# A change to a kernel

A Trainium2 kernel in raw Bass. Each change is traced through the code before it is run; then its result is given, and at the end why.

## The inputs

From the reference program:

~~~python
kernel_name = 'mk_gnn_resnorm_d4_gnn_r8_927f0b'
~~~

The reference program's inputs, by name, type and shape:

~~~text
x: float32 [12500, 64]
src: int32 [200000]
dst: int32 [200000]
edge_attr_64: float32 [200000, 64]
L0_gnn_W: float32 [64, 256]
L0_gnn_att_src: float32 [4, 64]
L0_gnn_att_dst: float32 [4, 64]
L0_gnn_bias: float32 [256]
L0_gnn_Wl: float32 [256, 64]
L0_gnn_bl: float32 [64]
L2_gnn_We_w: float32 [64, 64]
L2_gnn_We_b: float32 [64]
L2_gnn_eps: float32 [1, 1]
L2_gnn_W1: float32 [64, 128]
L2_gnn_b1: float32 [128]
L2_gnn_W2: float32 [128, 64]
L2_gnn_b2: float32 [64]
L3_gnn_Wl1: float32 [128, 64]
L3_gnn_bl1: float32 [128]
L3_gnn_Wr1: float32 [128, 64]
L3_gnn_Wl2: float32 [32, 128]
L3_gnn_bl2: float32 [32]
L3_gnn_Wr2: float32 [32, 128]
L3_gnn_Wl3: float32 [128, 32]
L3_gnn_bl3: float32 [128]
L3_gnn_Wr3: float32 [128, 32]
L3_gnn_Wl4: float32 [64, 128]
L3_gnn_bl4: float32 [64]
L3_gnn_Wr4: float32 [64, 128]
~~~

## The kernel

This version passes the check below. Parts that the changes do not touch are left out, as marked.

~~~python
import math
from contextlib import ExitStack
import concourse.bass as bass
from concourse import mybir
F32 = mybir.dt.float32
BF16 = mybir.dt.bfloat16
F16 = mybir.dt.float16
I16 = mybir.dt.int16
I32 = mybir.dt.int32
ALU = mybir.AluOpType
ACT = mybir.ActivationFunctionType
X_AXIS = mybir.AxisListType.X
P = 128
N_NODES = 12500
N_EDGES = 200000
D = 64
H = 4
HID = 128
LAT = 32
TILES = -(-N_NODES // P)
TAIL = N_NODES - (TILES - 1) * P
NPAD = TILES * P
C = 4
GE = P * C
SLOTS = 8
ROUNDS = -(-N_EDGES // (GE * SLOTS))
GROUPS = ROUNDS * SLOTS
FULL_GROUPS = N_EDGES // GE
EDGE_TAIL_P = (N_EDGES - FULL_GROUPS * GE) // C
TB = 7
BLOCKS = TILES // TB
HALF = TB * P // 2
NEG_SLOPE = 0.2
SCORE_RANGE = 16.0
FAR = -3e38
LN_EPS = 1e-5
GATW = H * D + H + 1
GAT_ROW = D + H
PAIRS = BLOCKS // 2
KT = 49
STEPS = KT // TB
CHUNK = 8
CHUNKS = KT * P // CHUNK
PER_TILE = P // CHUNK
WIDE_ROW = TILES * CHUNK
COLS = GROUPS * C
ROUND_COLS = SLOTS * C
TURN_SHARE = (1 << 16) // TB + 1
PIECES = [14, 14, 14, 7] * 2
PIECE_AT = [sum(PIECES[:j]) for j in range(len(PIECES))]
SRC_HALF = TILES // 2
UNIT = (TILES + 1) * LAT
assert STEPS * TB == KT and 2 * STEPS == BLOCKS and sum(PIECES) == TILES and WIDE_ROW % 2 == 0
assert PAIRS * 2 * TB == TILES and SLOTS % 4 == 0 and SLOTS & (SLOTS - 1) == 0 and (N_EDGES - FULL_GROUPS * GE) % C == 0
class Chain:
    def __init__(self, eng, sem):
        self.eng, self.sem, self.base, self.it, self.per, self.n = eng, sem, 0, 0, 0, 0
    def loop(self, it, per):
        if self.per == 0:
            self.base += self.n
        self.it, self.per, self.n = it, per, 0
    def __call__(self, ins):
        self.n += 1
        ins.then_inc(self.sem, 1)
        self.eng.wait_ge(self.sem, (self.base + self.n) if self.per == 0 else self.it * self.per + (self.base + self.n))
    def start(self, it, per):
        self.base, self.it, self.per, self.n = per, it, per, 0
    def close(self, trips):
        assert self.n == self.per, (self.n, self.per)
        self.base += trips * self.per
        self.it, self.per, self.n = 0, 0, 0
def build(nc, x, edge_attr, src_r, dst_r, dst_b, src_c, dst_c, w, out):
    ctx = ExitStack()
    with ctx:
        def sb(name, shape, dt=F32):
            return ctx.enter_context(nc.sbuf_tensor(name, shape, dt))
        def sem(name):
            return ctx.enter_context(nc.semaphore(name))
# ... lines 79 to 87 left out
        slots_free = {parts: sem(f"slots_free_{parts}") for parts in (1, 3)}
        gathered = {parts: [sem(f"gathered_{parts}_{s}") for s in range(SLOTS)] for parts in (1, 3)}
        for ps in passes:
            dt = F32 if ps["parts"] == 1 else BF16
            ps["table"] = nc.dram_tensor(f"table_{ps['name']}", (NPAD, ps["row"]), dt, kind="Internal").ap()
# ... lines 93 to 97 left out
            else:
                ps["nodes"] = nc.dram_tensor(f"nodes_{ps['name']}", (P, TILES * ps["row"]), BF16, kind="Internal").ap()
        counts = nc.dram_tensor("counts", (KT, P, TILES * P), BF16, kind="Internal").ap()
        ranges = nc.dram_tensor("ranges", (P, TB * 2), I32, kind="Internal").ap()
        STORING = ["gat", "gine", "sage1", "sage2", "sage3"]
# ... lines 103 to 105 left out
        step_sem = {key: sem(key) for key in step_users}
        def block_count(key, name, b):
            return b + (step_users[key].index(name) * BLOCKS + 1)
        tables_before, xp_before, stored = [], [], PAIRS
        for k, ps in enumerate(passes):
# ... lines 111 to 126 left out
        idx_loaded = [sem(f"idx_loaded_{s}") for s in range(SLOTS)]
# ... lines 128 to 150 left out
        X = sb("X", [P, TILES, D])
        ARENA = sb("ARENA", [P, 33602])
        taken = [0]
        def arena(cols, shape=None, dt=F32, at=None):
            if at is None:
                at, taken[0] = taken[0], taken[0] + cols
            assert at + cols <= 33602
            ap = ARENA[:, at:at + cols]
            return ap if dt is F32 else ap.bitcast(dt)
        ACC = arena(TILES * GATW)
        DEG = sb("DEG", [P, TILES])
        RDEG = sb("RDEG", [P, TILES])
        DST = sb("DST", [P, (GROUPS + 1) * C])
        NODE = sb("NODE", [P, TILES])
        TBASE = sb("TBASE", [P, TILES])
        COL = sb("COL", [P, P])
        BEHIND = sb("BEHIND", [P, 1])
        IDENT = sb("IDENT", [P, P])
        ZEROS = sb("ZEROS", [P, GATW], BF16)
        ZERO = ZEROS[:, 0:P]
        SPAN = sb("SPAN", [P, GROUPS + 1, 2], I32)
        SCHED = sb("SCHED", [P, BLOCKS + 2], I32)
        idx = sb("idx", [P, SLOTS, C], I32)
# ... lines 174 to 179 left out
        ONE = sb("ONE", [P, 1])
# ... lines 181 to 185 left out
        VALS = arena(TILES * 3 * H, dt=BF16).rearrange("p (t q k) -> p t q k", t=TILES, q=3)
        ASRC = arena(TILES * 2 * H).rearrange("p (t k) -> p t k", t=TILES)
        WSELF = arena(TILES * H).rearrange("p (t h) -> p t h", t=TILES)
        XP_AT, RING_AT, SLOTS_AT, INDEX_AT = 4 * UNIT, 4 * UNIT + 9408, 4 * UNIT + 9408 + 6272, 4 * UNIT + 9408 + 6272 + 4096
        XP_flat = arena(9408, dt=BF16, at=XP_AT)
        RING = arena(6272, dt=BF16, at=RING_AT).rearrange("p (b v) -> p b v", b=TILES)
        SRC16 = arena((COLS + ROUND_COLS) // 2, dt=I16, at=INDEX_AT)
        taken[0] = 0
        STAGE = arena(TILES * P, dt=BF16)
        MARKS = arena(8 * 512, dt=BF16)
# ... lines 196 to 198 left out
        KEY, AKEY = KEY_pad[:, 0:COLS], AKEY_pad[:, 0:COLS]
        BASES = arena(CHUNKS)
        RANGES = arena(P * TB * 2, dt=I32)
        dst_raw, src_raw, src_rows = arena(COLS, dt=I32), arena(COLS, dt=I32), arena(COLS, dt=I32)
        ends = arena(2 * COLS).rearrange("p (a j) -> p a j", a=2)
        FIRSTS, UPTO = arena(TB), arena(TB)
# ... lines 205 to 209 left out
        DSUM = sb("DSUM", [P, 2, 2 * D])
        MOST = sb("MOST", [P, 2])
        FLAG = sb("FLAG", [P, 1])
        HOTS = sb("HOTS", [P, 2])
        HOTS_I = sb("HOTS_I", [P, 2], I32)
        LASTS = sb("LASTS", [P, BLOCKS])
        TARGETS = sb("TARGETS", [P, STEPS + 1])
        INFO = sb("INFO", [P, 2], I32)
        GAINS = sb("GAINS", [P, STEPS], I32)
        rangev = sb("rangev", [P, 2 * H])
        WIDE = sb("WIDE", [P, 1], I32)
# ... lines 221 to 223 left out
        for k, ps in enumerate(passes):
# ... lines 225 to 244 left out
        def early(rows, cols):
            at = used[0]
            used[0] += cols
            return ACC[0:rows, at:at + cols]
        TOP = early(P, TILES * H).rearrange("p (t h) -> p t h", t=TILES)
# ... lines 250 to 252 left out
        W = early(D, H * D)
# ... lines 254 to 256 left out
        BD = early(P, 2 * P).rearrange("p (a k) -> p a k", a=2)
# ... lines 258 to 265 left out
        MST = sb("MST", [P, 2, D])
        CV = sb("CV", [P, D])
# ... lines 268 to 271 left out
        W2 = sb("W2", [P, D])
        b2 = sb("b2", [P, D])
        S1, S2 = sb("S1", [P, HID]), sb("S2", [HID, 2 * LAT])
        S3, S4 = sb("S3", [2 * LAT, HID]), sb("S4", [HID, 2 * D])
        sb1, sb2 = sb("sb1", [P, 1]), sb("sb2", [P, LAT])
        sb3, sb4 = sb("sb3", [P, 1]), sb("sb4", [P, D])
        hid = bigT[:, TB * P:2 * TB * P]
        def psum(name, cols):
            return ctx.enter_context(nc.psum_tensor(name, [P, cols], F32))
        ps_turn = psum("ps_turn", 2048)
        ps_hid = ps_turn[:, 0:1024]
        ps_dense = [ps_turn[:, 1024:1536], ps_turn[:, 1536:2048]]
        ps_out = psum("ps_out", 1024)
        ps_pair = psum("ps_pair", 1024)
        ps_agg = ps_pair[:, 0:512]
        ps_sums = [ps_out[:, 0:512], ps_agg[:, :], ps_out[:, 512:1024]]
        ps_exp_all = ps_pair[:, 512:1024]
        ps_gat = ps_exp_all[:, 64:64 + TB * D]
        ps_exp = ps_exp_all[:, 0:C * 2 * H].rearrange("p (c k) -> p c k", c=C)
        def units(lo, cols):
            return ARENA[:, lo * UNIT:lo * UNIT + (TILES + 1) * cols].rearrange("p (t k) -> p t k", k=cols)
        acc_of = [ACC[:, :].rearrange("p (t k) -> p t k", k=GATW)] + [
            units({"dev": 0, "gine": 0, "sage1": 0, "sage2": 3, "sage3": 1, "sage4": 0}[ps["name"]], ps["n"]) for ps in passes[1:]]
        Q2, Z, Q4 = units(2, LAT), units(0, LAT), units(2, D)
        const_loads = [
# ... lines 297 to 319 left out
        N_CONST = 16 * len(const_loads)
        block = ctx.enter_context(nc.Block())
        def upper_halves(ap):
            dims = ["a", "b", "c", "d"][:len(ap.shape) - 1]
            lead = " ".join(dims[:-1] + [""]) if len(dims) > 1 else ""
            last = dims[-1]
            axes = f"p {lead}"
            return ap.bitcast(BF16).rearrange(f"{axes}({last} two) -> {axes}{last} two", two=2)[(slice(None),) * len(ap.shape) + (1,)]
        def parts_of(n):
            return big[:, 0:n], big[:, TB * 2 * D:TB * 2 * D + n], tmp_flat[:, 2 * TB * D:2 * TB * D + n]
        def wide(eng):
            return eng.value_load(WIDE[0:1, 0:1], min_val=0, max_val=1)
        def settle(eng):
            eng.sem_inc(waits_passed, 1)
        def load_span(eng, regs, g):
            eng.reg_load(regs, SPAN[0:1, bass.ds(g, 1), :].rearrange("p a b -> p (a b)"))
        def load_spans(eng, spans, s, g):
            if s % 4 == 0:
                for q in range(2):
                    eng.reg_mov(spans[5][q], spans[3][q])
                eng.reg_load([reg for pair in spans[0:5] for reg in pair], SPAN[0:1, bass.ds(g, 5), :].rearrange("p a b -> p (a b)"))
        def this_span(eng, spans, s):
            return span(eng, spans[s % 4])
        def next_span(eng, spans, s):
            return span(eng, spans[s % 4 + 1])
        def last_span(eng, spans, s):
            return span(eng, spans[s % 4 - 1 if s % 4 else 5])
        def span(eng, regs):
            return (eng.snap(regs[0], min_val=0, max_val=TILES - 1), eng.snap(regs[1], min_val=1, max_val=TILES))
        def pieces_before(k, j):
            halves = len(PIECES) // 2
            return sum({"dev": 2 * KT if j < halves else 0}.get(p["name"], KT) for p in passes[1:k] if p["parts"] == 3)
        def units_before(k):
            return sum((4 if p["name"] == "dev" else 2) * KT for p in passes[1:k] if p["parts"] == 3)
        def pieces_of(k, half):
            both = range(len(PIECES))
            if passes[k]["name"] == "dev":
                return both[2 * half:2 * half + 2]
            return both[half * len(PIECES) // 2:(half + 1) * len(PIECES) // 2]
        def load_four(eng, spans, s, g):
            if s % 4 == 0:
                eng.reg_load([reg for pair in spans[0:4] for reg in pair], SPAN[0:1, bass.ds(g, 4), :].rearrange("p a b -> p (a b)"))
            return span(eng, spans[s % 4])
        def turn_registers(eng, name):
            return [eng.alloc_register(f"{name}_{q}") for q in ("turn_gain", "turn_share", "turn_base", "turn_first", "turn_upto")]
        def begin_turns(eng, turns):
            eng.reg_mov(turns[4], 0)
        def begin_step(eng, turns, b):
            gain, share, base, _, upto = turns
            eng.reg_load([gain], GAINS[0:1, bass.ds(b, 1)])
            eng.reg_mov(share, 0)
            eng.reg_mov(base, upto)
        def cold_rounds(eng, turns, r0, cold_round):
            gain, share, base, first, upto = turns
            eng.reg_mov(first, upto)
            eng.reg_add(share, share, gain)
            eng.reg_alu(upto, share, 16, ALU.arith_shift_right)
            eng.reg_add(upto, upto, base)
            first, upto = eng.snap(first, min_val=0, max_val=ROUNDS), eng.snap(upto, min_val=0, max_val=ROUNDS)
            with eng.If(first < upto):
                with eng.Fori(first, upto) as l:
                    cold_round(nc.s_assert_within(l + r0, 0, ROUNDS - 1, skip_runtime_bounds_check_because="upto <= ROUNDS - r0"))
# ... lines 382 to 397 left out
        def late_half(eng, b, late):
            with eng.If(b > 0):
                late(nc.s_assert_within(b - 1, 0, BLOCKS - 1, skip_runtime_bounds_check_because="b > 0"))
        @block.sync
        def _(sp):
            for dst, src in const_loads:
                sp.dma_start(dst, src).then_inc(loaded, 16)
            def feed(k):
                ps = passes[k]
                order = full_order[k]
                def load_dst(s, g):
                    sp.wait_ge(dstb_free, g + 1)
                    sp.dma_start(dstb[:, s % 2, :], dst_b[bass.ds(g, 1), :].rearrange("a e -> (a e)").partition_broadcast(P)).then_inc(dstb_loaded[s % 2], 16)
                def one(i, s, edges):
                    g = i * SLOTS + s
                    sp.wait_ge(ps["slots_free"], g + (order * GROUPS + 1))
                    sp.dma_start(idx[:, s, :], src_r[:, bass.ds(g * C, C)]).then_inc(idx_loaded[s], 16)
                    if ps["name"] == "gat":
                        load_dst(s + 1, g + 1)
                    if ps["name"] == "gine":
                        if not edges:
                            sp.sem_inc(edges_loaded[s], 16)
                        else:
                            sp.dma_start(ps["buf"][0:edges, s, :, D:2 * D],
                                         edge_attr[bass.ds(g * GE, edges * C), :].rearrange("(p c) d -> p c d", c=C)).then_inc(edges_loaded[s], 16)
                if ps["name"] == "gat":
                    load_dst(0, 0)
                if ps["name"] != "gine":
                    with sp.Fori(0, ROUNDS) as i:
                        for s in range(SLOTS):
                            one(i, s, P)
                else:
                    with sp.Fori(0, ROUNDS - 1) as i:
                        for s in range(SLOTS):
                            one(i, s, P)
                    for s in range(SLOTS):
                        g = (ROUNDS - 1) * SLOTS + s
                        one(ROUNDS - 1, s, P if g < FULL_GROUPS else EDGE_TAIL_P if g == FULL_GROUPS else 0)
            def build_sync(sp):
                sp.wait_ge(arena_open, 1)
                sp.dma_start(dst_raw, dst_c).then_inc(raw_loaded, 16)
                sp.dma_start(src_raw, src_c).then_inc(raw_loaded, 16)
                sp.dma_start(src_rows, src_r).then_inc(raw_loaded, 16)
                sp.wait_ge(ranges_in, 1)
                sp.dma_start(ranges, range_ends_i.rearrange("p m a -> p (m a)")).then_inc(ranges_stored, 16)
# ... lines 443 to 456 left out
            def load_piece(j, t, before):
                sp.wait_ge(piece_used[j], t + (before + 1))
                settle(sp)
                return lambda at: sp.dma_start(RING[:, PIECE_AT[j]:PIECE_AT[j] + PIECES[j], :],
                                               counts[bass.ds(t, 1), :, at * P:(at + PIECES[j]) * P].rearrange("a p (b v) -> p (a b) v", b=PIECES[j])
                                               ).then_inc(piece_loaded[j], 16)
# ... lines 463 to 480 left out
                def load_nodes(e, c):
                    sp.wait_ge(table_done, e * (16 * per) + 16 * (before + per))
                    settle(sp)
                    sp.dma_start(XP_flat[:, bass.ds(c * (TB * row), TB * row)], ps["nodes"][:, bass.ds(c * (TB * row), TB * row)]).then_inc(xp_loaded, 16)
# ... lines 485 to 501 left out
            with sp.If(wide(sp) > 0):
                with sp.Fori(0, GROUPS) as g:
                    sp.wait_ge(max_free, g + 1)
                    sp.dma_start(idx[:, 0, :], src_r[:, bass.ds(g * C, C)]).then_inc(max_loaded, 16)
                    sp.dma_start(dstb[:, 0, :], dst_b[bass.ds(g, 1), :].rearrange("a e -> (a e)").partition_broadcast(P)).then_inc(max_loaded, 16)
            feed(0)
# ... lines 508 to 514 left out
        def _(pool):
            pool.iota(COL[:, :], [[1, P]], base=0, channel_multiplier=0, allow_small_or_imprecise_dtypes=True).then_inc(consts_ready, 1)
            pool.iota(TBASE[:, :], [[P, TILES]], base=0, channel_multiplier=0, allow_small_or_imprecise_dtypes=True).then_inc(consts_ready, 1)
            pool.iota(NODE[:, :], [[P, TILES]], base=0, channel_multiplier=1, allow_small_or_imprecise_dtypes=True).then_inc(consts_ready, 1)
            pool.iota(BEHIND[:, :], [[1, 1]], base=TB, channel_multiplier=TB, allow_small_or_imprecise_dtypes=True).then_inc(consts_ready, 1)
            pool.memset(IDENT[:, :], 0.0).then_inc(consts_ready, 1)
            pool.wait_ge(consts_ready, 5)
            pool.affine_select(out=IDENT[:, :], in_=IDENT[:, :], compare_op=ALU.not_equal, fill=1.0, base=0,
                               pattern=[[-1, P]], channel_multiplier=1).then_inc(consts_ready, 1)
            pool.wait_ge(span_in, 1)
            pool.iota(big[:, 0:GROUPS], [[1, GROUPS]], base=0, channel_multiplier=0, allow_small_or_imprecise_dtypes=True).then_inc(group_numbers, 1)
            pool.partition_all_reduce(extreme[:, :, :].rearrange("p a g -> p (a g)"), extreme[:, :, :].rearrange("p a g -> p (a g)"),
                                      P, bass.bass_isa.ReduceOp.max).then_inc(span_red, 1)
# ... lines 528 to 531 left out
            with pool.If(wide(pool) > 0):
                with pool.Fori(0, GROUPS) as g:
                    pool.wait_ge(max_loaded, g * 32 + 32)
                    settle(pool)
                    for c in range(C):
                        pool.indirect_dma_start(passes[0]["buf"][:, 0, c, :], None, passes[0]["table"][:, :],
                                                bass.IndirectOffsetOnAxis(idx[:, 0, c:c + 1], 0)).then_inc(max_gathered, 16)
            def gather(ps, s):
                for c in range(C):
                    pool.indirect_dma_start(ps["buf"][:, s, c, 0:ps["row"]], None, ps["table"][:, :],
                                            bass.IndirectOffsetOnAxis(idx[:, s, c:c + 1], 0)).then_inc(ps["gathered"][s], 16)
            def gather_all(k):
                ps, order = passes[k], full_order[k]
                pool.wait_ge(table_done, 16 * tables_before[k])
                with pool.Fori(0, ROUNDS) as i:
                    for s in range(SLOTS):
                        pool.wait_ge(ps["slots_free"], i * SLOTS + (order * GROUPS + s + 1))
                        pool.wait_ge(idx_loaded[s], i * 16 + (order * ROUNDS * 16 + 16))
                        settle(pool)
                        gather(ps, s)
            def gather_cold(k):
                ps = passes[k]
                pool.wait_ge(table_done, 16 * tables_before[k])
                with pool.Fori(0, pool.value_load(INFO[0:1, 1:2], min_val=1, max_val=ROUNDS)) as i:
                    for s in range(SLOTS):
                        pool.reg_add(taken_slots, taken_slots, 1)
                        pool.wait_ge(ps["slots_free"], pool.snap(taken_slots, min_val=1, max_val=8 * GROUPS))
                        settle(pool)
                        gather(ps, s)
                pool.reg_add(taken_slots, taken_slots, SLOTS - 1)
            def build_pool():
                pool.wait_ge(arena_open, 1)
                pool.iota(spare[0], [[1, COLS]], base=0, channel_multiplier=0, allow_small_or_imprecise_dtypes=True).then_inc(build_numbers, 1)
                pool.iota(iota_f, [[1, WIDE_ROW]], base=0, channel_multiplier=0, allow_small_or_imprecise_dtypes=True).then_inc(build_numbers, 1)
                pool.iota(BASES, [[WIDE_ROW, CHUNKS]], base=0, channel_multiplier=0, allow_small_or_imprecise_dtypes=True).then_inc(build_numbers, 1)
                pool.iota(FIRSTS, [[CHUNK, TB]], base=0, channel_multiplier=CHUNK * TB, allow_small_or_imprecise_dtypes=True).then_inc(build_numbers, 1)
                pool.wait_ge(ends_in, 1)
                pool.partition_all_reduce(ends.rearrange("p a j -> p (a j)"), ends.rearrange("p a j -> p (a j)"),
                                          P, bass.bass_isa.ReduceOp.max).then_inc(ends_red, 1)
                pool.wait_ge(most_in, 1)
                pool.partition_all_reduce(MOST[:, :], MOST[:, :], P, bass.bass_isa.ReduceOp.max).then_inc(most_red, 1)
# ... lines 573 to 582 left out
        def node_tensor(pe, k, b):
            ps = passes[k]
            if ps["name"] in ("dev", "sage2", "sage4"):
                return
            pe.wait_ge(step_sem["stack_ready"], block_count("stack_ready", ps["name"], b))
            settle(pe)
            if ps["name"] == "gat":
                for j in range(2 * TB):
                    last = pe.transpose(ps_turn[:, j * P:(j + 1) * P], big[:, j * P:(j + 1) * P], IDENT[:, :])
                last.then_inc(step_sem["turned"], 1)
                return
            kdim = 2 * LAT if ps["name"] == "sage3" else 2 * D
            for j in range(TB):
                last = pe.transpose(ps_turn[0:kdim, j * P:(j + 1) * P], big[:, j * kdim:(j + 1) * kdim], IDENT[:, :])
            last.then_inc(step_sem["turned"], 1)
            wa = {"gine": W1S, "sage1": S1, "sage3": S3}[ps["name"]]
            wb = {"gine": W2, "sage1": S2, "sage3": S4}[ps["name"]]
            m = {"gine": D, "sage1": 2 * LAT, "sage3": 2 * D}[ps["name"]]
            pe.wait_ge(step_sem["copied"], block_count("copied", ps["name"], b))
            for q in range(2):
                last = pe.matmul(ps_hid[:, 512 * q:512 * q + HALF], wa[:, :], bigT[0:kdim, q * HALF:(q + 1) * HALF], start=True, stop=True)
            last.then_inc(step_sem["hidden"], 1)
            pe.wait_ge(step_sem["relued"], block_count("relued", ps["name"], b))
            for j in range(TB):
                last = pe.matmul(ps_out[:, j * m:(j + 1) * m], hid[:, j * P:(j + 1) * P], wb[:, :], start=True, stop=True)
            last.then_inc(step_sem["product"], 1)
        def gat_product(pe, b):
            pe.wait_ge(step_sem["copied"], block_count("copied", "gat", b))
            settle(pe)
            pe.wait_ge(product_read, b + 1)
            settle(pe)
            for j in range(TB):
                for q in range(2):
                    last = pe.matmul(ps_gat[:, j * D:(j + 1) * D], bigT[:, (2 * j + q) * P:(2 * j + q + 1) * P], MST[:, q, :],
                                     start=(q == 0), stop=(q == 1))
            last.then_inc(step_sem["product"], 1)
        @block.tensor
        def _(pe):
# ... lines 621 to 640 left out
            pe.wait_ge(prep_done, 3)
            pe.matmul(ps_agg[:, 0:P], biasb[:, 0, :], IDENT[:, :], start=True, stop=True).then_inc(prep_t, 1)
            with pe.Fori(0, PAIRS) as b:
                pe.wait_ge(score_in, b + 1)
                settle(pe)
                for q in range(2):
                    for j in range(TB):
                        last = pe.transpose(ps_turn[0:D, q * 1024 + j * P:q * 1024 + (j + 1) * P],
                                            big[:, (q * TB + j) * D:(q * TB + j + 1) * D], IDENT[:, :])
                    last.then_inc(score_t, 1)
                for q in range(2):
                    pe.wait_ge(score_c, b * 2 + (q + 1))
                    for j in range(q * TB, (q + 1) * TB):
                        last = pe.matmul(ps_out[:, j * 2 * H:(j + 1) * 2 * H], bigT[0:D, j * P:(j + 1) * P], Wa[:, :], start=True, stop=True)
                last.then_inc(score_mm, 1)
            def pass_tensor(k):
                ps = passes[k]
                gat = ps["name"] == "gat"
                n, parts, buf = ps["n"], ps["parts"], ps["buf"]
                hots = [onehot[0], onehot[1], onehot_rest] if parts == 1 else [onehot_h[0], onehot_h[1], onehot_rest_h]
                def aggregate(hot, s, done):
                    sums = ps_sums[hot]
                    if gat:
                        upper = upper_halves([*(onehots[:, q, :] for q in range(2)), onehot_rest_flat][hot])
                        for c in range(C):
                            for q in range(3):
                                pe.matmul(sums[:, H * D:H * D + (H if q else H + 1)], upper[:, c * P:(c + 1) * P],
                                          upper_halves(wparts[:, s % 2, c, q, 0:H if q else H + 1]),
# ... lines 669 to 679 left out
                def further_tile(prev):
                    pe.reg_add(rest, rest, 1)
                    count = pe.snap(rest, min_val=1, max_val=GROUPS * TILES)
                    pe.wait_ge(ps["rest_hot"], count)
                    settle(pe)
                    pe.wait_ge(ps["rest_acc"], count)
                    settle(pe)
                    aggregate(2, prev, ps["rest_agg"])
                def second_tile(prev, lo, hi):
                    with pe.If(lo + 1 < hi):
                        further_tile(prev)
                def further_tiles(prev, lo, hi):
                    with pe.If(lo + 2 < hi):
                        with pe.Fori(lo + 2, hi) as t:
                            further_tile(prev)
                def expand(g, lo, hi):
                    pe.wait_ge(logit_ready, g + 1)
                    pe.matmul(ps_exp_all[:, 0:C * 2 * H], ZERO[:, :], ZERO[:, 0:C * 2 * H], start=True, stop=False)
                    with pe.Fori(lo, hi) as t:
                        pe.reg_add(spread, spread, 1)
                        pe.wait_ge(nodehot_ready, pe.snap(spread, min_val=1, max_val=GROUPS * TILES))
                        for c in range(C):
                            for q in range(3):
                                last = pe.matmul(ps_exp[:, c, :], nodehot[:, c * P:(c + 1) * P],
                                                 VALS[:, bass.ds(t, 1), q, :].rearrange("p a k -> p (a k)"),
                                                 start=False, stop=False)
                        last.then_inc(expand_done, 1)
                    pe.matmul(ps_exp_all[:, 0:C * 2 * H], ZERO[:, :], ZERO[:, 0:C * 2 * H],
                              start=False, stop=True).then_inc(expand_open, 1)
                def one_round(i):
                    for s in range(SLOTS):
                        g = i * SLOTS + s
                        load_spans(pe, spans, s, g)
                        last = (s - 1) % SLOTS, *last_span(pe, spans, s)
                        second_tile(*last)
                        if gat:
                            expand(g + 1, *next_span(pe, spans, s))
                        further_tiles(*last)
                        if gat:
                            pe.wait_ge(messages_ready, g * 2 + 2)
                            settle(pe)
                            pe.wait_ge(ps["first_hot"], g + 2)
                        else:
                            pe.wait_ge(ps["gathered"][s], i * (16 * C) + (full_order[k] * ROUNDS + 1) * 16 * C)
                        settle(pe)
                        if ps["name"] == "gine":
                            pe.wait_ge(edges_loaded[s], i * 16 + 16)
                            settle(pe)
                        if not gat:
                            pe.wait_ge(ps["first_hot"], g + 1)
                            settle(pe)
                            pe.wait_ge(ps["first_acc"], g + 1)
# ... lines 732 to 734 left out
                    pe.reg_mov(reg, value)
                pe.wait_ge(pass_open, full_order[k] + 1)
                if gat:
                    pe.reg_mov(spread, 0)
                    pe.sem_inc(expand_done, 1)
                    load_span(pe, spans[0], 0)
                    expand(0, *span(pe, spans[0]))
                pe.matmul(ps_agg[:, 0:n], ZERO[:, :], ZEROS[:, 0:n], start=True, stop=True).then_inc(ps["first_agg"], 1)
                def dense(b, late=None):
                    if late:
                        late()
                    node_tensor(pe, k, b)
                def finish():
                    second_tile(SLOTS - 1, *span(pe, spans[3]))
                    further_tiles(SLOTS - 1, *span(pe, spans[3]))
                sweep(pe, one_round, finish, dense,
                      (lambda b: gat_product(pe, b)) if gat else None)
            def build_tensor():
                half, more = pe.alloc_register("pe_half"), pe.alloc_register("pe_more")
                bounds = [pe.alloc_register(f"pe_bound{q}") for q in range(8)]
                pe.reg_mov(half, 0)
                pe.reg_mov(more, 0)
                pe.wait_ge(ranges_loaded, 16)
                def count(c, marks, opens, closes):
                    for q in range(2):
                        at = (c % 2) * 1024 + q * 512
                        last = pe.matmul(ps_turn[:, at:at + WIDE_ROW // 2], marks[:, 0:P], marks[:, P + q * (WIDE_ROW // 2):P + (q + 1) * (WIDE_ROW // 2)],
                                         start=opens, stop=closes)
                    return last
                with pe.Fori(0, CHUNKS // 4) as i:
                    pe.reg_load(bounds, RANGES[0:1, bass.ds(i * 8, 8)])
                    for c in range(4):
# ... lines 767 to 783 left out
                        settle(pe)
                        count(c, MARKS[:, at + 1024:at + 2048], False, True).then_inc(chunk_done, 1)
            seen, turn, bank = pe.alloc_register("pe_pair"), pe.alloc_register("pe_turn"), pe.alloc_register("pe_bank")
            arrived = pe.alloc_register("pe_arrived")
            turns = turn_registers(pe, "pe")
            def dense_unit(k, t, u, srcs):
                ps = passes[k]
                n = 3 * ps["n"]
                XP = XP_flat[:, 0:srcs * n].rearrange("p (b w) -> p b w", b=srcs)
# ... lines 793 to 803 left out
            def pass_dense(k):
                ps = passes[k]
                n, buf, row = ps["n"], ps["buf"], ps["row"]
                dev = ps["name"] == "dev"
                def cold_round(r):
                    pe.reg_add(arrived, arrived, 16 * C)
                    for s in range(SLOTS):
                        lo, hi = load_four(pe, spans, s, r * SLOTS + s)
                        pe.wait_ge(ps["gathered"][s], pe.snap(arrived, min_val=1, max_val=len(passes) * ROUNDS * 16 * C))
                        settle(pe)
                        with pe.Fori(lo, hi) as t:
                            pe.reg_add(seen, seen, 1)
                            count = pe.snap(seen, min_val=1, max_val=len(passes) * GROUPS * TILES)
                            pe.wait_ge(pair_hot, count)
                            settle(pe)
                            pe.wait_ge(pair_acc, count)
                            settle(pe)
                            hot = onehot_ring[:, bass.ds(pe.snap(turn, min_val=0, max_val=1024), GE)]
                            sums = ps_pair[:, bass.ds(pe.snap(bank, min_val=0, max_val=512), n)]
                            for c in range(C):
                                for q in range(3):
                                    last = pe.matmul(sums, hot[:, c * P:(c + 1) * P], buf[:, s, c, q * n:(q + 1) * n],
                                                     start=(c == 0 and q == 0), stop=(c == C - 1 and q == 2))
                            last.then_inc(pair_agg, 1)
                            pe.reg_alu(turn, turn, 1024, ALU.bitwise_xor)
                            pe.reg_alu(bank, bank, 512, ALU.bitwise_xor)
# ... lines 830 to 875 left out
        def _(act):
# ... lines 877 to 897 left out
            def node_scalar(k, b, blk):
                ps = passes[k]
                name = ps["name"]
                if name in ("gine", "sage1", "sage3"):
                    kdim = 2 * LAT if name == "sage3" else 2 * D
                    bias = {"gine": b1, "sage1": sb1, "sage3": sb3}[name]
                    act.wait_ge(step_sem["turned"], block_count("turned", ps["name"], b))
                    act.activation(bigT[0:kdim, 0:TB * P], ps_turn[0:kdim, 0:TB * P], ACT.Copy).then_inc(step_sem["copied"], 1)
                    act.wait_ge(step_sem["hidden"], block_count("hidden", ps["name"], b))
                    act.activation(hid.rearrange("p (q n) -> p q n", q=2),
                                   ps_hid.rearrange("p (q n) -> p q n", q=2)[:, :, 0:HALF], ACT.Relu,
                                   bias=bias[:, :]).then_inc(step_sem["relued"], 1)
                if name == "dev":
                    act.wait_ge(dev_in, b + 1)
                    act.activation(tmp[:, 1, 0:TB * D], tmp[:, 1, 0:TB * D], ACT.Sqrt).then_inc(dev_out, 1)
                if name in ("gat", "dev", "gine", "sage4"):
                    act.wait_ge(step_sem["var_ready"], block_count("var_ready", ps["name"], b))
                    act.activation(small[:, 2, 0:TB], small[:, 1, 0:TB], ACT.Sqrt).then_inc(step_sem["std_ready"], 1)
                act.wait_ge(rows_ready[k + 1], b + 1)
                if name == "sage4":
# ... lines 918 to 947 left out
            def gat_copy(b, late):
                late()
                act.wait_ge(step_sem["turned"], block_count("turned", "gat", b))
                act.activation(bigT[:, :], ps_turn[:, 0:TB * H * D], ACT.Copy).then_inc(step_sem["copied"], 1)
            for k in range(len(passes)):
                if k == 0:
# ... lines 954 to 968 left out
        def same(dst, src):
            return nc.vector.tensor_scalar(dst, src, 1.0, None, ALU.mult)
        def node_vector(ve, step, k, split, b, blk):
            ps = passes[k]
            name, acc = ps["name"], acc_of[k]
            def blocked(ap):
                return ap[:, bass.ds(blk * TB, TB), :]
            def view(buf, cols):
                return buf.rearrange("p (t k) -> p t k", t=TB) if cols is None else buf[:, 0:TB * cols].rearrange("p (t k) -> p t k", t=TB)
            def bcast(ap, cols):
                return ap.unsqueeze(2).broadcast_to([P, TB, cols])
            def row(ap, cols=D):
                return ap.unsqueeze(1).broadcast_to([P, TB, cols])
            def layer_norm(b, y, dst):
# ... lines 983 to 990 left out
                ve.sem_inc(step_sem["var_ready"], 1)
                ve.wait_ge(step_sem["std_ready"], block_count("std_ready", ps["name"], b))
                step(ve.reciprocal(std, std))
                step(ve.tensor_tensor(dst, y, bcast(std, D), ALU.mult))
                return 8
            def store_parts(cols):
                v = parts_of(TB * cols)
                for q in range(2):
                    step(ve.tensor_tensor(v[q + 1], v[q], upper_halves(v[q]), ALU.subtract))
                ve.sem_inc(rows_ready[k + 1], 1)
# ... lines 1001 to 1006 left out
            if name == "gat":
                ve.wait_ge(step_sem["product"], block_count("product", ps["name"], b))
                step(ve.tensor_tensor(y, view(ps_gat, D), xb, ALU.add))
                ve.sem_inc(product_read, 1)
# ... lines 1011 to 1013 left out
                if not isinstance(b, int):
                    ve.wait_ge(step_sem["turned"], block_count("turned", "gat", b) + 1)
                    settle(ve)
                step(same(both[:, :, 0:D], xb))
# ... lines 1018 to 1038 left out
            if name == "gine":
# ... lines 1040 to 1045 left out
                ve.sem_inc(step_sem["stack_ready"], 1)
                ve.wait_ge(step_sem["product"], block_count("product", ps["name"], b))
                step(ve.tensor_tensor(y, view(ps_out, D), xb, ALU.add))
                step(ve.tensor_tensor(y, y, row(b2[:, :]), ALU.add))
# ... lines 1050 to 1052 left out
            if name == "sage1":
# ... lines 1054 to 1056 left out
                ve.sem_inc(step_sem["stack_ready"], 1)
                ve.wait_ge(step_sem["product"], block_count("product", ps["name"], b))
                prod = view(ps_out, 2 * LAT)
                pv = view(big, LAT)
# ... lines 1061 to 1102 left out
        def _(ve):
            step, late_step = Chain(ve, chain_sem), Chain(ve, late_chain_sem)
            LATE_STEPS = 14
# ... lines 1106 to 1254 left out
            def split(value, dst, part_axis):
                for q in range(3):
                    step(ve.tensor_copy(part_axis(dst, q), value))
                    if q < 2:
                        step(ve.tensor_tensor(value, value, part_axis(dst, q), ALU.subtract))
# ... lines 1260 to 1272 left out
                def hot(q, cols, t):
                    return ve.scalar_tensor_tensor(oh[q], DST[:, bass.ds(cols, C)].unsqueeze(2).broadcast_to([P, C, P]),
                                                   TBASE[:, bass.ds(t, 1)], COL[:, :].unsqueeze(1).broadcast_to([P, C, P]),
                                                   ALU.subtract, ALU.is_equal)
                def add(t, q):
                    a = acc[:, bass.ds(t, 1), :]
                    return ve.tensor_tensor(a, a, ps_sums[q][:, 0:n].unsqueeze(1), ALU.add)
                def rest_begin(g, lo, hi):
                    with ve.If(lo + 1 < hi):
                        hot(2, g * C, nc.s_assert_within(lo + 1, 1, TILES - 1, skip_runtime_bounds_check_because="lo + 1 < hi")).then_inc(ps["rest_hot"], 1)
# ... lines 1283 to 1298 left out
                        ve.sem_inc(ps["slots_free"], 1)
                def spread_dst(i, s, lo, hi):
                    ve.wait_ge(dstb_loaded[s % 2], i * (SLOTS // 2 * 16) + (16 * (s // 2) + 16))
                    settle(ve)
                    with ve.Fori(lo, hi) as t:
                        ve.wait_ge(expand_done, ve.snap(spread, min_val=1, max_val=GROUPS * TILES + 1))
                        ve.tensor_scalar(nodehot[:, :], dstb[:, s % 2, :], NODE[:, bass.ds(t, 1)], None, ALU.is_equal).then_inc(nodehot_ready, 1)
                        ve.reg_add(spread, spread, 1)
# ... lines 1307 to 1340 left out
                def finish():
                    rest_begin(GROUPS, *span(ve, spans[3]))
                    sum_last(0, GROUPS, *span(ve, spans[3]), frees=False)
                    ve.wait_ge(ps["first_acc"], GROUPS + 2)
                    settle(ve)
# ... lines 1346 to 1370 left out
                def dense(b, late_half=None):
                    step.loop(b, per)
                    if gat:
                        gat_normalise(ve, step, b)
                        late_half()
                    else:
                        node_vector(ve, step, k, split, b, b)
                def late(b):
                    late_step.start(b, LATE_STEPS)
                    node_vector(ve, late_step, k, split, b, b)
                    assert late_step.n == late_step.per
# ... lines 1382 to 1438 left out
                def mark(marks, q, j, ready):
                    ve.tensor_scalar(marks[:, P:P + WIDE_ROW], IOTA16, BASES[:, bass.ds(q, 1)], KEY_pad[:, bass.ds(j, 1)],
                                     ALU.add, ALU.is_equal).then_inc(ready, 1)
                    ve.tensor_scalar(marks[:, 0:P], COL16, AKEY_pad[:, bass.ds(j, 1)], None, ALU.is_equal).then_inc(ready, 1)
# ... lines 1443 to 1504 left out
                def take_indices(s, g):
                    ve.tensor_copy(idx[:, s, :], SRC16[:, bass.ds(g * C, C)]).then_inc(ps["slots_free"], 1)
                def hot(cols, t):
                    ring = onehot_ring[:, bass.ds(ve.snap(turn, min_val=0, max_val=1024), GE)].rearrange("p (c v) -> p c v", c=C)
                    return ve.scalar_tensor_tensor(ring, DST[:, bass.ds(cols, C)].unsqueeze(2).broadcast_to([P, C, P]),
                                                   TBASE[:, bass.ds(t, 1)], COL[:, :].unsqueeze(1).broadcast_to([P, C, P]),
                                                   ALU.subtract, ALU.is_equal)
                def add():
                    a = acc[:, bass.ds(ve.snap(prev, min_val=0, max_val=TILES), 1), :]
                    return ve.tensor_tensor(a, a, ps_pair[:, bass.ds(ve.snap(bank, min_val=0, max_val=512), n)].unsqueeze(1), ALU.add)
# ... lines 1515 to 1531 left out
                def flush():
                    ve.reg_add(after, pairs, 1)
                    count = ve.snap(after, min_val=1, max_val=len(passes) * GROUPS * TILES)
                    ve.wait_ge(pair_agg, count)
                    settle(ve)
                    ve.wait_ge(pair_acc, count)
                    settle(ve)
                    step(add())
                    settle(ve)
                    ve.reg_mov(prev, TILES)
                def take_dense(t, u, half):
                    done = u * 2 + (units_before(k) + half + 1)
                    j = pieces_of(k, half)[-1]
                    ve.wait_ge(piece_used[j], u + (pieces_before(k, j) + 2))
                    settle(ve)
                    ve.tensor_reduce(DSUM[:, half, 0:n], ps_dense[half][:, 0:3 * n].rearrange("p (q v) -> p v q", q=3), X_AXIS, ALU.add).then_inc(dense_read, 1)
                    ve.wait_ge(dense_read, done + 2)
                    settle(ve)
                    a = acc[:, bass.ds(t, 1), :]
                    ve.scalar_tensor_tensor(a, DSUM[:, half, 0:n].unsqueeze(1), FLAG[:, 0:1], a, ALU.mult, ALU.add).then_inc(dense_added, 1)
                    ve.wait_ge(dense_added, done)
                    settle(ve)
                def unit(t, u, rounds):
                    take_dense(t, u, 0)
                    if rounds:
                        cold_rounds(ve, turns, r0, cold_round)
                    take_dense(t, u, 1)
# ... lines 1559 to 1596 left out
WEIGHTS = ["L0_gnn_W", "L0_gnn_att_src", "L0_gnn_att_dst", "L0_gnn_bias", "L0_gnn_Wl", "L0_gnn_bl",
# ... lines 1598 to 1600 left out
def kernel(**inputs):
# ... lines 1602 to 1619 left out
    aps = {name: nc.dram_tensor(name, a.shape, mybir.dt.from_np(a.dtype), kind="ExternalInput").ap()
           for name, a in arrays.items()}
    out = nc.dram_tensor("out", (NPAD, D), F32, kind="ExternalOutput").ap()
# ... lines 1623 to 1626 left out
~~~

## The check

Each version is built for the chip and then run in the instruction-level simulator with its race detector on. The run must end, and the outputs must be finite and agree with the reference within bounds. A version can fail by a data race, a semaphore race, a deadlock, NaN or inf, wrong values, a read of memory that it has not written, or a refusal by the build. The simulator fills memory that was never written with NaN and refuses most reads of bytes that still belong to an earlier tile. The race detector takes semaphore waits and drains, with what follows from them, as order. Queue order serves between TensorE's matmuls and transposes, except in the row-tile case below; on another engine it does not order a compute instruction's write after an earlier compute instruction's read, whatever the distance. It also counts as data races, when nothing orders them, two engines on one PSUM bank and 32-partition quadrant, reads included; two matmuls from different row tiles of one tiling mode into one bank and quadrant; and two Pool instructions in which different Q7 cores both read or both write the same 16 partitions, the cores being counted from each operand's start partition. A wait on an engine's compute instruction covers its earlier compute instructions. Most reads of SBUF or PSUM bytes last written under another tensor's name are refused, padding included.

## Change 1, to the kernel above

~~~diff
--- before.py
+++ after.py
@@ -46,6 +46,7 @@
 COLS = GROUPS * C
 ROUND_COLS = SLOTS * C
 TURN_SHARE = (1 << 16) // TB + 1
+AHEAD = 5
 PIECES = [14, 14, 14, 7] * 2
 PIECE_AT = [sum(PIECES[:j]) for j in range(len(PIECES))]
 SRC_HALF = TILES // 2
@@ -281,6 +282,7 @@
         ps_turn = psum("ps_turn", 2048)
         ps_hid = ps_turn[:, 0:1024]
         ps_dense = [ps_turn[:, 1024:1536], ps_turn[:, 1536:2048]]
+        ps_fill = [ps_turn[:, 2048 - P:2048], ps_turn[:, 0:2 * P]]
         ps_out = psum("ps_out", 1024)
         ps_pair = psum("ps_pair", 1024)
         ps_agg = ps_pair[:, 0:512]
@@ -408,12 +410,12 @@
                 def load_dst(s, g):
                     sp.wait_ge(dstb_free, g + 1)
                     sp.dma_start(dstb[:, s % 2, :], dst_b[bass.ds(g, 1), :].rearrange("a e -> (a e)").partition_broadcast(P)).then_inc(dstb_loaded[s % 2], 16)
+                def load_idx(s, g):
+                    sp.wait_ge(ps["slots_free"], g + (order * GROUPS + 1))
+                    sp.dma_start(idx[:, s % SLOTS, :], src_r[:, bass.ds(g * C, C)]).then_inc(idx_loaded[s % SLOTS], 16)
                 def one(i, s, edges):
                     g = i * SLOTS + s
-                    sp.wait_ge(ps["slots_free"], g + (order * GROUPS + 1))
-                    sp.dma_start(idx[:, s, :], src_r[:, bass.ds(g * C, C)]).then_inc(idx_loaded[s], 16)
-                    if ps["name"] == "gat":
-                        load_dst(s + 1, g + 1)
+                    load_idx(s, g)
                     if ps["name"] == "gine":
                         if not edges:
                             sp.sem_inc(edges_loaded[s], 16)
@@ -422,10 +424,16 @@
                                          edge_attr[bass.ds(g * GE, edges * C), :].rearrange("(p c) d -> p c d", c=C)).then_inc(edges_loaded[s], 16)
                 if ps["name"] == "gat":
                     load_dst(0, 0)
-                if ps["name"] != "gine":
-                    with sp.Fori(0, ROUNDS) as i:
+                    for s in range(AHEAD):
+                        load_idx(s, s)
+                    with sp.Fori(0, ROUNDS - 1) as i:
                         for s in range(SLOTS):
-                            one(i, s, P)
+                            load_idx(s + AHEAD, i * SLOTS + (s + AHEAD))
+                            load_dst(s + 1, i * SLOTS + (s + 1))
+                    for s in range(SLOTS):
+                        if s + AHEAD < SLOTS:
+                            load_idx(s + AHEAD, (ROUNDS - 1) * SLOTS + s + AHEAD)
+                        load_dst(s + 1, (ROUNDS - 1) * SLOTS + s + 1)
                 else:
                     with sp.Fori(0, ROUNDS - 1) as i:
                         for s in range(SLOTS):
@@ -653,6 +661,9 @@
                     for j in range(q * TB, (q + 1) * TB):
                         last = pe.matmul(ps_out[:, j * 2 * H:(j + 1) * 2 * H], bigT[0:D, j * P:(j + 1) * P], Wa[:, :], start=True, stop=True)
                 last.then_inc(score_mm, 1)
+            def fill(n, wide):
+                for _ in range(n):
+                    pe.matmul(ps_fill[wide], ZERO[:, :], ZEROS[:, 0:P << wide], start=True, stop=True)
             def pass_tensor(k):
                 ps = passes[k]
                 gat = ps["name"] == "gat"
@@ -693,10 +704,12 @@
                         with pe.Fori(lo + 2, hi) as t:
                             further_tile(prev)
                 def expand(g, lo, hi):
+                    fill(5, 0)
                     pe.wait_ge(logit_ready, g + 1)
                     pe.matmul(ps_exp_all[:, 0:C * 2 * H], ZERO[:, :], ZERO[:, 0:C * 2 * H], start=True, stop=False)
                     with pe.Fori(lo, hi) as t:
                         pe.reg_add(spread, spread, 1)
+                        fill(5, 0)
                         pe.wait_ge(nodehot_ready, pe.snap(spread, min_val=1, max_val=GROUPS * TILES))
                         for c in range(C):
                             for q in range(3):
@@ -716,6 +729,7 @@
                             expand(g + 1, *next_span(pe, spans, s))
                         further_tiles(*last)
                         if gat:
+                            fill(6, 0)
                             pe.wait_ge(messages_ready, g * 2 + 2)
                             settle(pe)
                             pe.wait_ge(ps["first_hot"], g + 2)
@@ -814,6 +828,7 @@
                         with pe.Fori(lo, hi) as t:
                             pe.reg_add(seen, seen, 1)
                             count = pe.snap(seen, min_val=1, max_val=len(passes) * GROUPS * TILES)
+                            fill(3, 1)
                             pe.wait_ge(pair_hot, count)
                             settle(pe)
                             pe.wait_ge(pair_acc, count)
~~~

### Trace

1. The diff, hunk by hunk.
- Hunk 1: the constant `AHEAD = 5`.
- Hunk 2: `ps_fill` holds two views of `ps_turn`, columns 1920..2047 (`wide` = 0) and columns 0..255 (`wide` = 1).
- Hunks 3 and 4: `load_idx` is split out of `one`. The gat feed loads `idx` of group g+5 just before `dstb` of group g+1. This touches `slots_free`, `idx_loaded`, `dstb_free` and `dstb_loaded`. Every non-gat name now takes the `else` branch.
- Hunk 5: `fill(n, wide)` issues n matmuls of `ZERO` by `ZEROS` into `ps_fill[wide]`, with no wait and no increment.
- Hunk 6: `fill(5, 0)` at the head of `expand` and in each trip of its loop.
- Hunk 7: `fill(6, 0)` before the `messages_ready` wait in gat's `one_round`.
- Hunk 8: `fill(3, 1)` in each trip of the tile loop of `cold_round` in `pass_dense`.

2. Constants. TILES = 98, GE = 512, ROUNDS = ceil(200000/4096) = 49, GROUPS = 392, TB = 7, BLOCKS = 14, GATW = 261. `ps_turn` has 2048 fp32 columns. The Trainium skill, PSUM — Partial Sum Buffer, gives 512 fp32 per bank, so it spans four banks, called 0 to 3. `ps_fill[0]` lies in bank 3, `ps_fill[1]` in bank 0, both on all four quadrants.

3. Operands of `fill`. `ZERO` is [128,128] bf16; `ZEROS[:, 0:P << wide]` is 128 or 256 columns, within 261. The outputs are 128 and 256 fp32 columns, each inside one bank, and are views of the same tensor `ps_turn`. `ZEROS` is already read by the first matmul of `expand`, and `fill` comes after `pe.wait_ge(pass_open, ...)`. The writer of `ZEROS` is left out. No space is added, so the build has nothing new to refuse here.

4. Counts in the gat feed. The prologue loads g = 0..4 into slots 0..4. Trip i = 0 loads g = 5..12 (slots 5,6,7,0,..,4); i = 24 loads 197..204; i = 47 loads 381..388; the tail with s = 0..2 loads 389..391. That is each of the 392 groups once, slot g % 8, so `idx_loaded[s]` still gains 16 per round, matching `i * 16 + (order * ROUNDS * 16 + 16)` in `gather_all`. `load_dst` runs g = 0, then 1..384, then 385..392: the same 393 loads as before. Is `idx` overwritten while a gather reads it? `sp.wait_ge(ps["slots_free"], g + (order * GROUPS + 1))` is unchanged per group and closes it.

5. Can the new order deadlock? `load_dst` of g+1 now sits behind a wait for `slots_free >= g + 6`. Eight slots imply an initial credit, so that wait needs a release about three groups back. The initial value is in left-out lines, so the margin cannot be counted. No cycle shows in the printed lines.

6. The `else` branch. For a name other than gine, `one` only calls `load_idx`, and ROUNDS − 1 trips plus an unrolled round give the same 392 loads. The counts agree.

7. `fill(·, 0)` against readers of bank 3 in the gat pass. `node_tensor` for gat transposes j = 0..13 into `ps_turn[:, j * P:(j + 1) * P]`, columns 0..1791, and then `last.then_inc(step_sem["turned"], 1)` followed by `return`. ScalarE's `gat_copy` waits on `turned` and reads `ps_turn[:, 0:TB * H * D]` = 0..1791. Columns 1536..1791 are in bank 3. The fill writes 1920..2047: different columns, same bank, same quadrants. The Trainium skill, PSUM — Partial Sum Buffer, states that two engines on one bank and quadrant collide even at disjoint columns, and the check counts that as a data race.

8. Is there an order between that read and the fills? TensorE waits on `copied` only in `gat_product`, passed to `sweep` as the late half: `(lambda b: gat_product(pe, b)) if gat else None`. `dense(b, late)` runs `late()` first and `node_tensor` second, and `late_half` hands over `b - 1`. For b = 0: no late half, transposes of block 0, `turned` = 1. For b = 1: `gat_product(0)` waits `copied >= 1`, then transposes block 1. For b = 7 the same with `copied >= 7`. So the `copied` wait for block b comes only at the start of dense(b+1). `sweep` is left out; it receives `one_round`, `finish` and `dense`, and `SCHED` is sized [P, BLOCKS + 2]. The late-half structure printed here leaves ScalarE's copy of block b running after TensorE leaves dense(b). Any `one_round` run between dense(b) and dense(b+1) issues `fill(5, 0)` at s = 0 through `expand(g + 1, ...)`, before even the `logit_ready` wait. The waits ahead of it (`second_tile`: `rest_hot`, `rest_acc`) name VectorE work, not the copy. In the passing version nothing in `one_round` wrote `ps_turn`, so no wait there was needed. No printed line orders the fill against ScalarE's read of bank 3.

9. The other earlier users of bank 3 in the printed lines. The score loop transposes into `q * 1024 + j * P`, up to column 1919, and TensorE waits `score_c` for each half before that half's matmuls, so the first `expand(0, ...)` fill is behind those reads. The fill's `start=True` clears bank 3's written bits, but the transposes do not accumulate and the data in 1536..1791 is untouched, so no wrong values come from it.

10. `fill(3, 1)` against bank 0 in `pass_dense`. The dense units use `ps_dense`, banks 2 and 3, and the cold tiles use `ps_pair`; neither is bank 0. Bank 0 holds the node-phase transposes and `ps_hid`. In `node_tensor`, TensorE waits `copied` and then `relued` before its last matmuls, so both ScalarE reads of bank 0 for block b are covered before any later fill. The fills are TensorE instructions with full 128-row operands and precede the next transposes in queue order. For dev, sage2 and sage4 `node_tensor` returns at once. `dense_unit` and the body of `pass_dense` are partly left out. On the printed lines `pe.wait_ge(step_sem["relued"], ...)` closes this fill against the node-phase reads of gine, sage1 and sage3.

11. Weighing. The build has no new space or illegal operand. The feed counts match, and a deadlock there is only possible, on unseen credits. `fill(3, 1)` is ordered. The remaining fault is `fill(·, 0)` writing bank 3 while `gat_copy` reads columns 1536..1791 of the same bank, with the `copied` wait deferred to the next dense call. It appears once a round follows a dense block, which depends on the unprinted `sweep`. The forecast is a PSUM bank conflict reported as a data race in the gat pass.

Verdict before the run: it fails with a data race (chance of passing: 24 in 100).

### Result

The version failed with a data race.

~~~text
PsumBankConflict: PSUM bank conflict (core 0): PE WRITE(ps_turn) and the earlier Activation READ(ps_turn) both use PSUM bank 3, partitions 0-31, and nothing orders them: the earlier instruction is Activation instruction #690 and engine PE is only synchronized with Activation instructions through #689.
Prior Instruction I-9069 : ACT Activation wait:S[turned]>=R[Activation_tmp_8854] out=[dt.float32@bigT_set:[[1792, 128], [1, 1792]]] in=[dt.float32@ps_turn_set:[[2048, 128], [1, 1792]], 0, 1, 0] func=ActivationFunctionType.Copy  update:S[copied]++1
Current Instruction I-2509 :  PE Matmult out=[dt.float32@ps_turn_set+1920:[[2048, 128], [1, 128]]] in=[dt.bfloat16@ZEROS_set:[[261, 128], [1, 128]], dt.bfloat16@ZEROS_set:[[261, 128], [1, 128]]] start_tensor_calc=True stop_tensor_calc=True tile_size=(128, 128) tile_position=(0, 0) 
~~~

## Why change 1 failed

Another version passed the same check. Against the failing version:

~~~diff
--- before.py
+++ after.py
@@ -758,6 +758,9 @@
                     if late:
                         late()
                     node_tensor(pe, k, b)
+                    if gat:
+                        pe.wait_ge(step_sem["copied"], block_count("copied", "gat", b))
+                        settle(pe)
                 def finish():
                     second_tile(SLOTS - 1, *span(pe, spans[3]))
                     further_tiles(SLOTS - 1, *span(pe, spans[3]))
~~~

`ps_fill[0]` is `ps_turn[:, 2048 - P:2048]`, columns 1920..2047, in bank 3 (1536..2047). `gat_copy` on ScalarE reads `ps_turn[:, 0:TB * H * D]`, columns 0..1791, which reaches 256 columns into bank 3. For gat, `node_tensor` increments `turned` and returns. TensorE's wait on `copied` comes only in `gat_product`, the late half of the next block. A following `fill(n, 0)` (I-2509, offset 1920; likely one in `expand`, the message does not name the call) writes bank 3 unordered with the copy I-9069: PE is synchronized through #689, and the copy is #690.

The deciding rule, from the message and from the Trainium skill, PSUM — Partial Sum Buffer: two engines on one bank and quadrant collide even at disjoint columns. In the passing kernel the printed round code never wrote `ps_turn`, and `gat_product`'s `copied` wait preceded the next transposes.

The repair adds `pe.wait_ge(step_sem["copied"], block_count("copied", "gat", b))` after `node_tensor`. The copy itself increments `copied`, so later fills start after the read has finished. This cures the fault and does not merely silence the check.

A chip would be harmed when the two overlap: that page reports a collision error (status 1004) and mostly wrong data for the colliding reader, here `bigT`. Not run on a chip.

The trace in hindsight. Steps 7 and 8 decided it: the fill at 1920..2047 shares bank 3 with the copy's columns 1536..1791, and the `copied` wait is deferred to `gat_product`. Step 8 rested on the left-out `sweep`; the message likely settles that a round follows a dense block. Step 3 (writer of `ZEROS`), step 5 (`slots_free` credits) and step 10 (`dense_unit`, `pass_dense`) also rested on left-out lines. The passing version keeps the new feed order and `fill(3, 1)`, so step 5's deadlock doubt and step 10's bank 0 question are settled for the simulator only.

To carry over. When filler matmuls are aimed at unused PSUM columns, compute the bank they land in (512 fp32 columns each) and list every ScalarE or VectorE access to that bank. Then find the TensorE wait that covers each access before the first filler, especially where that wait is deferred to a late half.
